# A change to a kernel

A Trainium2 kernel in raw Bass. Each change is traced through the code before it is run; then its result is given, and at the end why.

## The inputs

From the reference program:

~~~python
kernel_name = 'mk_gnn_preln_d2_gnn_r32_57a91c'
~~~

The reference program's inputs, by name, type and shape:

~~~text
x: float32 [50000, 128]
src: int32 [50000]
dst: int32 [50000]
edge_attr_4: float32 [50000, 4]
edge_weight: float32 [50000]
L0_gnn_ln1_g: float32 [128]
L0_gnn_ln1_b: float32 [128]
L0_gnn_Wq: float32 [128, 128]
L0_gnn_bq: float32 [128]
L0_gnn_Wk: float32 [128, 128]
L0_gnn_bk: float32 [128]
L0_gnn_Wv: float32 [128, 128]
L0_gnn_bv: float32 [128]
L0_gnn_We: float32 [128, 4]
L0_gnn_Wskip: float32 [128, 128]
L0_gnn_bskip: float32 [128]
L0_gnn_Wbeta: float32 [1, 384]
L0_gnn_ln2_g: float32 [128]
L0_gnn_ln2_b: float32 [128]
L0_gnn_W1: float32 [512, 128]
L0_gnn_b1: float32 [512]
L0_gnn_W2: float32 [128, 512]
L0_gnn_b2: float32 [128]
L1_gnn_W1_w: float32 [128, 128]
L1_gnn_W1_b: float32 [128]
~~~

## The kernel

This version passes the check below. Parts that the changes do not touch are left out, as marked.

~~~python
from contextlib import ExitStack, contextmanager
import numpy as np
import concourse.bass as bass
from concourse import mybir
F32 = mybir.dt.float32
I32 = mybir.dt.int32
U16 = mybir.dt.uint16
BF16 = mybir.dt.bfloat16
ALU = mybir.AluOpType
ACT = mybir.ActivationFunctionType
AX = mybir.AxisListType
P = 128
D = 128
H = 4
C = D // H
# ... lines 16 to 18 left out
GR = G * P
META = ED + 2
MSG = D + H
ROW0 = MSG + H
ROW1 = D + 1
EPS = 1e-5
NEG = -3.0e38
# ... lines 26 to 38 left out
    for step in range(ways * start):
# ... lines 40 to 43 left out
    for step in range(ways * end, n + depth - 1):
# ... lines 45 to 48 left out
    def mark(self, ins):
        ins.then_inc(self.sem, 1)
        self.k += 1
    def wait(self):
        self.eng.wait_ge(self.sem, self.base + self.k)
    def step(self, ins):
        self.mark(ins)
        self.wait()
def build(nc, x, src, dst, ea, ln1g, ln1b, wq, bq, wk, bk, wv, bv, we, wskip, bskip, wbeta,
          ln2g, ln2b, w1, b1, w2, b2, wl, bl, out):
    N, E = x.shape[0], src.shape[0]
    NGN = -(-N // GR)
    NGE = -(-E // GR)
    TE, EP = NGE * G, NGE * GR
    HI = N // P + 1
    RB = max(r for r in range(1, P + 1) if TE % r == 0)
    NB = TE // RB
    HB = -(-HI // P)
    assert N >= 3 * GR and NGE >= 4 and E % 16 == 0 and N < 65536 and TE <= 512 and HI <= 512
# ... lines 68 to 77 left out
    through_d = dram("through_d", [TE])
# ... lines 79 to 83 left out
    node_row_d = dram("node_row_d", [HI * P], I32)
    dinv_d = dram("dinv_d", [HI * P])
    with ExitStack() as top:
# ... lines 87 to 101 left out
        ident = sb("ident", [P, P])
        tri = sb("tri", [P, P])
        ones = sb("ones", [P, P])
        src_col = sb("src_col", [P, TE], I32)
        dst_col = sb("dst_col", [P, TE], I32)
        lohi = sb("lohi", [P, TE, 2])
        meta = sb("meta", [P, TE, META])
# ... lines 109 to 111 left out
        deg = sb("deg", [P, HI])
# ... lines 113 to 131 left out
        headmap = sb("headmap", [H, D])
        fix_at = sb("fix_at", [RB, NB], I32)
        through = sb("through", [P, TE])
        node_row = sb("node_row", [P, NGN, G], I32)
        dinv = sb("dinv", [P, NGN, G])
        with phase() as (ctx, t, s):
# ... lines 138 to 154 left out
            lohi_i = t("lohi_i", [P, TE, 2], I32)
# ... lines 156 to 174 left out
            thr_set, rows_set = s("thr_set"), s("rows_set")
# ... lines 176 to 300 left out
            with block:
                @block.sync
                def _(sp):
                    nodes_a_sync(sp)
                    sp.wait_ge(rows_set, 3)
# ... lines 306 to 311 left out
                    sp.dma_start(through[:], through_d.unsqueeze(0).broadcast_to([P, TE])).then_inc(thr_in, 16)
# ... lines 313 to 331 left out
                def _(pool):
                    chain = Chain(pool, pool_step)
                    g = nc.gpsimd
                    chain.mark(g.memset(ident[:], 0.0))
# ... lines 336 to 339 left out
                    chain.mark(g.affine_select(out=ident[:], in_=ident[:], compare_op=ALU.not_equal, fill=1.0, base=0,
# ... lines 341 to 350 left out
                def _(dve):
# ... lines 352 to 364 left out
                    v.tensor_copy(d16[:], dstf[:, :, 1:P + 1]).then_inc(rows_set, 1)
# ... lines 366 to 370 left out
                    v.tensor_scalar(pf[:], pf[:], NEG, None, ALU.mult).then_inc(rows_set, 1)
                    v.tensor_scalar(pb[:], pb[:], NEG, None, ALU.mult).then_inc(rows_set, 1)
# ... lines 373 to 415 left out
                    chain.step(v.tensor_tensor(wb_row[:], wb[:, 1, :], wb[:, 2, :], ALU.subtract))
# ... lines 417 to 430 left out
                def _(pe):
# ... lines 432 to 434 left out
                    for b in range(NB):
                        if b >= 2:
                            pe.wait_ge(cols_copied, b - 1)
                        t_.transpose(pbank[b % 2][:, 0:RB], srcf[:, b, :], ident[0:RB, 0:RB])
                        t_.transpose(pbank[b % 2][:, P:P + RB], dstf[:, b, 1:P + 1], ident[0:RB, 0:RB]).then_inc(cols_t, 1)
                    for b in range(NB):
                        if b >= 2:
                            pe.wait_ge(ea_copied, b - 1)
                        for j in range(ED):
                            last = t_.transpose(pbank[2 + b % 2][:, j * P:j * P + RB],
                                                eaw[:, b, :].rearrange("r (e j) -> r e j", j=ED)[:, :, j], ident[0:RB, 0:RB])
# ... lines 446 to 449 left out
                    t_.transpose(pbank[7][0:ED, 0:D], rawe[:], ident[:]).then_inc(we_t, 1)
                    for n in range(8):
                        last = t_.transpose(pbank[4 + n // 4][:, n % 4 * D:(n % 4 + 1) * D], raw[:, n, :], ident[:])
# ... lines 453 to 455 left out
                    for n in range(4):
                        last = t_.transpose(pbank[0][:, n * D:(n + 1) * D], raw2[:, n * D:(n + 1) * D], ident[:])
                    last.then_inc(w_t, 1)
                    t_.transpose(pbank[1][:, 0:D], raw[:, 8, :], ident[:]).then_inc(w_t, 1)
# ... lines 460 to 466 left out
        with phase() as (ctx, t, s):
# ... lines 468 to 475 left out
            alpha = t("alpha", [P, 2, G, H])
            v_sb = t("v_sb", [P, 2, G, D])
            penf_sb, penb_sb = t("penf_sb", [G * H, 2, P]), t("penb_sb", [G * H, 2, P])
            dst_sb = t("dst_sb", [P, 2, GR], U16)
            run_max, seg_max = t("run_max", [G * H, P]), t("seg_max", [G * H, P])
            below, weight = t("below", [G * H, P]), t("weight", [G * H, P])
            msgs = t("msgs", [P, 2, G, MSG])
            same = t("same", [P, 2, G, P])
            is_lo, is_hi = t("is_lo", [P, 2, G, P], BF16), t("is_hi", [P, 2, G, HI], BF16)
# ... lines 485 to 488 left out
            p_alpha, p_back, p_ea = p_small[0:G * H, 0:P], p_small[:, P:P + 2 * G * H], p_small[0:G * META, 256:256 + P]
            gathered = [[s(f"gathered{a}{b}") for b in range(4)] for a in range(2)]
            dst_in, pen_in, stored = ([s(f"{n}{a}") for a in range(2)] for n in ("e0_dst_in", "e0_pen_in", "e0_stored"))
            turned, z_copied, projected, valued, q_ready, scored, v_copied = (s(n) for n in ("turned", "z_copied", "projected", "valued", "q_ready", "scored", "v_copied"))
# ... lines 493 to 501 left out
            with block:
                @block.gpsimd
                def _(pool):
                    def gather(g, slot, use):
# ... lines 506 to 509 left out
                        for u in range(4):
                            at_least(pool, turned, 4 * g + u - 7)
# ... lines 512 to 520 left out
                def _(sp):
                    def half(new, old):
                        if new:
# ... lines 524 to 529 left out
                            for to, of in ((penf_sb, pen_f), (penb_sb, pen_b)):
                                rows = of[bass.ds(g * GR, GR)].rearrange("(t e) -> t e", t=G).unsqueeze(1).broadcast_to([G, H, P])
# ... lines 532 to 542 left out
                def _(pe):
                    t_ = nc.tensor
                    def turn_ea(g, slot, use):
# ... lines 546 to 548 left out
                        t_.transpose(p_ea, metag[:, slot].rearrange("p t j -> p (t j)"), ident[:]).then_inc(ea_turned, 1)
                    def turn(g, slot, use, u):
                        pe.wait_ge(gathered[slot][u], 64 * (use + 1))
                        at_least(pe, z_copied, 4 * g + u - 1)
                        for j, z in enumerate((zs, zd)):
                            for k in range(2):
                                last = t_.transpose(p_tr[u % 2][:, (2 * j + k) * P:(2 * j + k + 1) * P], z[:, slot, 2 * u + k], ident[:])
                        last.then_inc(turned, 1)
# ... lines 557 to 572 left out
                    def count(g, slot, use, u):
                        pe.wait_ge(counted, 4 * g + u + 1)
                        for k in (2 * u, 2 * u + 1):
                            first = isinstance(g, int) and g == 0 and k == 0
                            final = isinstance(g, int) and g == NGE - 1 and k == G - 1
                            last = t_.matmul(p_deg[:, 0:HI], is_lo[:, slot, k], is_hi[:, slot, k], start=first, stop=final)
# ... lines 579 to 585 left out
                    def half(new, old):
# ... lines 587 to 589 left out
                        if old:
                            pe.wait_ge(alpha_ready, old[0] + 1)
                            pe.wait_ge(ea_ready, old[0] + (2 if new else 1))
                            t_.transpose(p_alpha, alpha[:, old[1]].rearrange("p t h -> p (t h)"), ident[:]).then_inc(alpha_turned, 1)
# ... lines 594 to 596 left out
                        if old:
# ... lines 598 to 600 left out
                            t_.transpose(p_back[:, 0:G * H], weight[:], ident[0:G * H, 0:G * H])
                            t_.transpose(p_back[:, G * H:2 * G * H], seg_max[:], ident[0:G * H, 0:G * H]).then_inc(back_turned, 1)
# ... lines 603 to 623 left out
                def _(act):
                    a = nc.scalar
                    def copy_z(g, slot, use, u):
                        act.wait_ge(turned, 4 * g + u + 1)
# ... lines 628 to 636 left out
                    def half(new, old):
# ... lines 638 to 650 left out
                        if old:
                            act.wait_ge(back_turned, g + 1)
                            at_least(act, summed, 4 * (g - 1))
                            a.activation(msgs[:, slot, :, D:MSG], p_back[:, 0:G * H].rearrange("p (t h) -> p t h", t=G), ACT.Copy).then_inc(weights_ready, 1)
                            at_least(act, stored[slot], 16 * use)
                            a.activation(rows_sb[:, slot, :, MSG:ROW0], p_back[:, G * H:2 * G * H].rearrange("p (t h) -> p t h", t=G), ACT.Copy).then_inc(weights_ready, 1)
# ... lines 657 to 674 left out
                def _(dve):
                    v = nc.vector
                    def score(g, slot, use, u):
# ... lines 678 to 684 left out
                        last = v.tensor_reduce(alpha[:, slot, 2 * u:2 * u + 2].rearrange("p t h -> p (t h)"),
                                               prod[:].rearrange("p t (h c) -> p (t h) c", h=H), AX.X, ALU.add)
                        last.then_inc(alpha_ready if u == 3 else prod_ready, 1)
                    def compare(g, slot, use, u):
                        if u == 0:
                            dve.wait_ge(dst_in[slot], 16 * (use + 1))
                            at_least(dve, summed, 4 * (g - 1))
                            at_least(dve, deg_done, 4 * (g - 1))
                        for k in (2 * u, 2 * u + 1):
                            last = v.tensor_scalar(same[:, slot, k], dst_sb[:, slot, k * P:(k + 1) * P], metag[:, slot, k, META - 1:META], None, ALU.is_equal)
                        last.then_inc(same_ready, 1)
                        for k in (2 * u, 2 * u + 1):
                            v.tensor_scalar(is_lo[:, slot, k], iota16[:, 0:P], lohig[:, slot, k, 0:1], None, ALU.is_equal)
                            last = v.tensor_scalar(is_hi[:, slot, k], iota16[:, 0:HI], lohig[:, slot, k, 1:2], None, ALU.is_equal)
                        last.then_inc(counted, 1)
                    def message(g, slot, use, u):
                        if u == 0:
                            dve.wait_ge(weights_ready, 2 * g + 1)
                        dve.wait_ge(v_copied, 4 * g + u + 1)
                        w = msgs[:, slot, 2 * u:2 * u + 2, D:MSG].unsqueeze(3).broadcast_to([P, 2, H, C])
                        v.tensor_tensor(msgs[:, slot, 2 * u:2 * u + 2, 0:D].rearrange("p t (h c) -> p t h c", h=H),
                                        v_sb[:, slot, 2 * u:2 * u + 2].rearrange("p t (h c) -> p t h c", h=H), w, ALU.mult).then_inc(msg_ready, 1)
                    def scan(g, slot, use):
                        dve.wait_ge(alpha_turned, g + 1)
                        dve.wait_ge(pen_in[slot], 32 * (use + 1))
                        at_least(dve, weighted, g)
                        at_least(dve, back_turned, g)
                        v.tensor_tensor_scan(run_max[:], penf_sb[:, slot], p_alpha, NEG, ALU.add, ALU.max).then_inc(scanned, 1)
                        dve.wait_ge(scanned, 3 * g + 1)
                        v.tensor_tensor_scan(seg_max[:, ::-1], penb_sb[:, slot, ::-1], run_max[:, ::-1], NEG, ALU.add, ALU.max).then_inc(scanned, 1)
                        dve.wait_ge(scanned, 3 * g + 2)
                        v.tensor_tensor(below[:], p_alpha, seg_max[:], ALU.subtract).then_inc(scanned, 1)
                    def half(new, old):
                        if new:
                            g, slot, use = new
                            at_least(dve, ea_turned, g - 1)
                            v.tensor_copy(metag[:, slot], meta[:, bass.ds(g * G, G)]).then_inc(meta_ready, 1)
                            v.tensor_copy(lohig[:, slot], lohi[:, bass.ds(g * G, G)]).then_inc(meta_ready, 1)
                        if old:
                            scan(*old)
                            dve.wait_ge(meta_ready, 2 * old[0] + 2)
                            compare(*old, 0)
                        for u in range(4):
                            if new:
                                score(*new, u)
                            if old:
                                message(*old, u)
                                if u < 3:
                                    compare(*old, u + 1)
                    v.memset(wea1[:], 0.0).then_inc(zeroed, 1)
                    v.memset(wea[:], 0.0).then_inc(zeroed, 1)
                    chain = Chain(dve, e0_step)
                    chain.mark(v.memset(ones3[:], 1.0))
                    for row, n, parts, times in ((b2_row[:], D, b2_parts, 4), (bsk_row[0:3, :], D + 1, bsk_parts, 2)):
                        chain.step(v.tensor_copy(part1[:, 0:n], row))
                        chain.step(v.tensor_tensor(rest[:, 0:n], row, part1[:, 0:n], ALU.subtract))
                        chain.step(v.tensor_copy(part2[:, 0:n], rest[:, 0:n]))
                        chain.step(v.tensor_tensor(rest[:, 0:n], rest[:, 0:n], part2[:, 0:n], ALU.subtract))
                        chain.step(v.tensor_copy(part3[:, 0:n], rest[:, 0:n]))
                        chain.step(v.tensor_scalar(mixed3[:, 0:n], part1[:, 0:n], ident[0:3, 0:1], None, ALU.mult))
                        chain.step(v.scalar_tensor_tensor(mixed3[:, 0:n], part2[:, 0:n], ident[0:3, 1:2], mixed3[:, 0:n], ALU.mult, ALU.add))
                        chain.step(v.scalar_tensor_tensor(mixed3[:, 0:n], part3[:, 0:n], ident[0:3, 2:3], mixed3[:, 0:n], ALU.mult, ALU.add))
                        for j in range(times):
                            chain.mark(v.tensor_copy(parts[:, j * n:(j + 1) * n], mixed3[:, 0:n]))
                        chain.wait()
                    pipeline(dve, NGE, 2, half)
                    dve.wait_ge(deg_done, 4 * NGE)
                    v.tensor_copy(deg[:], p_deg[:, 0:HI]).then_inc(prod_ready, 1)
                    dve.wait_ge(prod_ready, 3 * NGE + 1)
        with phase() as (ctx, t, s):
            pbank = [ctx.enter_context(nc.psum_tensor(f"pm{n}", [P, 512], F32)) for n in range(8)]
            first_r, last_r = t("first_r", [RB, NB, ROW0]), t("last_r", [RB, NB, ROW0])
            before_r, joined = t("before_r", [RB, NB, ROW0]), t("joined", [RB, NB, ROW0])
            cum, tot = t("cum", [P, HI]), t("tot", [P, HI])
            none, row_f, dinv_f = t("none", [P, HI]), t("row_f", [P, HI]), t("dinv_f", [P, HI])
            deg1, root, some = t("deg1", [P, HI]), t("root", [P, HI]), t("some", [P, HI])
            row_i, dinv_r = t("row_i", [P, HB, P], I32), t("dinv_r", [P, HB, P])
            msg_t, den_t, max_t = t("msg_t", [D, TE]), t("den_t", [H, TE]), t("max_t", [H, TE])
            stop4, decay, gain = t("stop4", [H, TE]), t("decay", [H, TE]), t("gain", [H, TE])
            msg_c, den_c, max_c = t("msg_c", [D, TE + 1]), t("den_c", [H, TE + 1]), t("max_c", [H, TE + 1])
            top_m, wf, wb_ = t("top_m", [RB, NB, H]), t("wf", [RB, NB, H]), t("wb_", [RB, NB, H])
            part = t("part", [RB, NB, MSG])
            ends_in, tables_out, tables_in, fixed = s("m_ends_in"), s("m_tables_out"), s("m_tables_in"), s("m_fixed")
            pe_t, act_x, dve_s, powed = s("m_pe"), s("m_act"), s("m_dve"), s("m_powed")
            deg_ready, cum_ready, rows_t, rows_set = s("deg_ready"), s("cum_ready"), s("rows_t"), s("m_rows_set")
            turned, copied, exps_in, expanded, back, joined_s = s("m_turned"), s("m_copied"), s("exps_in"), s("expanded"), s("m_back"), s("m_joined")
            chained, floats = s("chained"), s("m_floats")
# ... lines 772 to 777 stand in the diff
                def _(sp):
                    ends = rows0[0:EP, :].rearrange("(b r e) c -> r b e c", b=NB, r=RB)
                    sp.dma_start(first_r[:], ends[:, :, 0, :]).then_inc(ends_in, 16)
                    sp.dma_start(last_r[:], ends[:, :, P - 1, :]).then_inc(ends_in, 16)
                    sp.wait_ge(rows_set, HB)
                    for b in range(HB):
                        n = min(P, HI - b * P)
                        for table, rows in ((node_row_d, row_i), (dinv_d, dinv_r)):
                            sp.dma_start(table[b * P * P:(b * P + n) * P].rearrange("(h l) -> h l", l=P), rows[0:n, b, :]).then_inc(tables_out, 16)
                    sp.wait_ge(tables_out, 32 * HB)
                    load_table(sp, node_row_d, node_row)
                    sp.wait_ge(tables_in, 64)
                @block.gpsimd
                def _(pool):
                    pool.wait_ge(joined_s, 1)
                    for b in range(NB):
                        pool.indirect_dma_start(out=rows0, out_offset=bass.IndirectOffsetOnAxis(ap=fix_at[:, b:b + 1], axis=0),
                                                in_=joined[:, b, :], in_offset=None, bounds_check=EP - 1, oob_is_err=False).then_inc(fixed, 16)
                    pool.wait_ge(fixed, 16 * NB)
                @block.tensor
                def _(pe):
                    t_ = nc.tensor
                    t_.matmul(pbank[0][:, 0:HI], tri[:], deg[:], start=True, stop=True)
                    t_.matmul(pbank[1][:, 0:HI], ones[:], deg[:], start=True, stop=True).then_inc(pe_t, 1)
                    pe.wait_ge(ends_in, 32)
                    for b in range(NB):
                        cols = slice(b * RB, (b + 1) * RB)
                        t_.transpose(pbank[2][:, cols], last_r[:, b, 0:D], ident[0:RB, 0:RB])
# ... lines 806 to 821 stand in the diff
                        at = b % 3 * ROW0
                        o = pbank[b // 3][0:RB, :]
                        t_.transpose(o[:, at:at + D], msg_c[:, cols], ident[:])
                        t_.transpose(o[:, at + D:at + MSG], den_c[:, cols], ident[0:H, 0:H])
                        last = t_.transpose(o[:, at + MSG:at + ROW0], max_c[:, cols], ident[0:H, 0:H])
                    last.then_inc(back, 1)
                @block.scalar
                def _(act):
# ... lines 830 to 843 stand in the diff
                    chain = Chain(dve, dve_s)
# ... lines 845 to 850 stand in the diff
                    chain.step(v.tensor_tensor(tot[:], tot[:], pbank[1][:, 0:HI], ALU.subtract))
                    chain.step(v.tensor_tensor(cum[:], tot[:], pbank[0][:, 0:HI], ALU.add))
                    chain.step(v.scalar_tensor_tensor(cum[:], cum[:], -1.0, some[:], ALU.add, ALU.mult))
                    v.tensor_tensor(cum[:], cum[:], none[:], ALU.add).then_inc(floats, 1)
                    dve.wait_ge(powed, 1)
                    chain.step(v.reciprocal(row_f[:], root[:]))
                    chain.step(v.tensor_tensor(root[:], row_f[:], row_f[:], ALU.mult))
# ... lines 858 to 881 stand in the diff
                    dve.wait_ge(exps_in, 2)
                    chain.wait()
                    v.tensor_tensor_scan(den_c[:, 1:TE + 1], decay[:], den_t[:], 0.0, ALU.mult, ALU.add).then_inc(chained, 1)
# ... lines 885 to 890 stand in the diff
                        chain.mark(v.tensor_copy(before_r[:, b, :], pbank[b // 3][0:RB, at:at + ROW0]))
                    chain.wait()
                    chain.step(v.tensor_tensor(top_m[:], first_r[:, :, MSG:ROW0], before_r[:, :, MSG:ROW0], ALU.max))
                    chain.mark(v.tensor_copy(joined[:, :, MSG:ROW0], top_m[:]))
                    v.tensor_tensor(wf[:], first_r[:, :, MSG:ROW0], top_m[:], ALU.subtract).then_inc(copied, 1)
                    v.tensor_tensor(wb_[:], before_r[:, :, MSG:ROW0], top_m[:], ALU.subtract).then_inc(copied, 1)
                    dve.wait_ge(act_x, 4)
                    for o, rows, w in ((joined, first_r, wf), (part, before_r, wb_)):
                        chain.mark(v.tensor_tensor(o[:, :, D:MSG], rows[:, :, D:MSG], w[:], ALU.mult))
                        for b in range(NB):
                            chain.mark(v.tensor_tensor(o[:, b, 0:D].rearrange("r (h c) -> r h c", h=H), rows[:, b, 0:D].rearrange("r (h c) -> r h c", h=H),
                                                       w[:, b, :].unsqueeze(2).broadcast_to([RB, H, C]), ALU.mult))
                    chain.wait()
                    v.tensor_tensor(joined[:, :, 0:MSG], joined[:, :, 0:MSG], part[:], ALU.add).then_inc(joined_s, 1)
        with phase() as (ctx, t, s):
            ps = lambda name: ctx.enter_context(nc.psum_tensor(name, [P, 512], F32))
            WAYS = 4
            x_sb = t("xb", [P, WAYS, G, D])
            agg = t("agg", [P, 2, G, ROW0])
            at_n = t("at_n", [P, 2, G], I32)
            norm = t("normb", [P, 2, 4, G])
            h_sb, z_sb = t("hb", [P, 2, G, D]), t("zb", [P, G, D])
            z_t = t("ztb", [P, 2, 4, P])
            den, recip, wa_sum = t("den", [P, G, H]), t("recip", [P, G, H]), t("wa_sum", [P, 2, G])
            attn, hat, wa_prod = t("attn", [P, 2, G, D]), t("hat", [P, 2, G, D]), t("wa_prod", [P, G, D])
            diff = t("diff", [P, G, D])
            logit, gate_e, gate_1, gate = t("logit", [P, G]), t("gate_e", [P, G]), t("gate_1", [P, G]), t("gate", [P, G])
            x_l = t("x_l", [P, 2, G, D])
            six2, mv2, var2 = t("six2", [P, G, 6]), t("mv2", [P, G, 2]), t("var2", [P, G])
            six3, mv3, var3 = t("six3", [P, G, 6]), t("mv3", [P, G, 2]), t("var3", [P, G])
            norm2 = t("norm2", [P, 2, 2, G])
            norm3 = t("norm3", [P, 2, 5, G])
            z2, z2_t = t("z2", [P, G, D]), t("z2_t", [P, 2, 4, P])
            act1 = t("act1", [P, 2, 4, 4 * P])
            x_xl = t("x_xl", [P, 2, G, D])
            x1_sb, h2_sb = t("x1b", [P, 2, G, D]), t("h2b", [P, 2, G, ROW1])
            p_zt, p_z2t = ps("p_zt"), ps("p_z2t")
            p_skip = [ps("p_skip0"), ps("p_skip1")]
            p_f1 = [ps("p_f10"), ps("p_f11")]
            p_f2 = [ps("p_f20"), ps("p_f21")]
            S = {n: s("b_" + n) for n in (
                "at_ready tab_ready h_ready z_ready zt_turned zt_copied skipped skip_ready recips attn_ready "
                "wa_ready gate_exp hat_ready xxl_ready xl_ready bn2 var2 rstd2 norm2_ready "
                "gates norm3s z2_ready z2_turned z2_copied f1_done f1_copied f2_done y_ready bn3 var3 rstd3 norm3_ready h2_ready").split()}
            x_in = [s(f"b_x_in{a}") for a in range(WAYS)]
            agg_in, x1_out, h2_out = ([s(f"b_{n}{a}") for a in range(2)] for n in ("agg_in", "x1_out", "h2_out"))
            def flow(eng, half):
                def split(*groups):
                    half(*[(v[0], v[1] % 2, 2 * v[2] + v[1] // 2, v[1], v[2]) if v else None for v in groups])
                pipeline(eng, NGN, 6, split, WAYS)
            block = nc.Block()
            with block:
                @block.sync
                def _(sp):
                    def half(load, prep, gating, mlp, ending, last):
                        if load:
                            g, slot, use, x_slot, x_use = load
                            at_least(sp, S["xxl_ready"], g - WAYS + 1)
                            hold(sp, held)
                            rows = x[bass.ds(first_row(g), GR), :].rearrange("(p t) d -> p t d", t=G)
                            sp.dma_start(x_sb[:, x_slot], rows).then_inc(x_in[x_slot], 16)
                        if ending:
                            g, slot, use, *_ = ending
                            if isinstance(g, int) and g == NGN - 1:
                                sp.wait_ge(x1_out[1 - slot], 16 * ((g - 1) // 2 + 1))
                            sp.wait_ge(S["y_ready"], 2 * g + 2)
                            hold(sp, held)
                            rows = bass.ds(first_row(g), GR)
                            sp.dma_start(x1_table[rows, :].rearrange("(p t) d -> p t d", t=G), x1_sb[:, slot]).then_inc(x1_out[slot], 16)
                        if last:
                            g, slot, use, *_ = last
                            if isinstance(g, int) and g == NGN - 1:
                                sp.wait_ge(h2_out[1 - slot], 16 * ((g - 1) // 2 + 1))
                            sp.wait_ge(S["h2_ready"], g + 1)
                            hold(sp, held)
                            sp.dma_start(h2_table[bass.ds(first_row(g), GR), :].rearrange("(p t) d -> p t d", t=G), h2_sb[:, slot]).then_inc(h2_out[slot], 16)
                    flow(sp, half)
                    for n in range(2):
                        sp.wait_ge(x1_out[n], 16 * ((NGN - n + 1) // 2))
                        sp.wait_ge(h2_out[n], 16 * ((NGN - n + 1) // 2))
# ... lines 971 to 1008 left out
                def _(pe):
                    t_ = nc.tensor
                    def turn_z2(g, slot, q):
                        pe.wait_ge(S["z2_ready"], 2 * g + q + 1)
                        at_least(pe, S["z2_copied"], 2 * g + q)
                        for k in range(4):
                            last = t_.transpose(p_z2t[:, k * P:(k + 1) * P], z2[:, 4 * q + k], ident[:])
                        last.then_inc(S["z2_turned"], 1)
                    def turn_z(g, slot, q):
                        pe.wait_ge(S["z_ready"], 2 * g + q + 1)
                        at_least(pe, S["zt_copied"], 2 * g + q)
                        for k in range(4):
                            last = t_.transpose(p_zt[:, k * P:(k + 1) * P], z_sb[:, 4 * q + k], ident[:])
# ... lines 1022 to 1129 left out
                def _(dve):
                    v = nc.vector
                    def half(load, prep, gating, mlp, ending, last):
# ... lines 1133 to 1144 left out
                        if gating:
                            g, slot, use, *_ = gating
                            dve.wait_ge(S["wa_ready"], 2 * g + 2)
                            for u in range(4):
                                dve.wait_ge(S["skipped"], 4 * g + u + 1)
                                both = p_skip[u % 2][:, 0:2 * (D + 1)].rearrange("p (t c) -> p t c", t=2)
                                v.tensor_tensor(diff[:, 2 * u:2 * u + 2], both[:, :, 0:D], attn[:, slot, 2 * u:2 * u + 2], ALU.subtract)
                                v.tensor_tensor(logit[:, 2 * u:2 * u + 2], both[:, :, D], wa_sum[:, slot, 2 * u:2 * u + 2], ALU.add).then_inc(S["skip_ready"], 1)
                        if prep:
# ... lines 1154 to 1159 left out
                            v.tensor_tensor(attn[:, slot].rearrange("p t (h c) -> p t h c", h=H), agg[:, slot, :, 0:D].rearrange("p t (h c) -> p t h c", h=H),
                                            recip[:].unsqueeze(3).broadcast_to([P, G, H, C]), ALU.mult).then_inc(S["attn_ready"], 1)
# ... lines 1162 to 1216 left out
                        if ending:
# ... lines 1218 to 1221 left out
                            v.tensor_copy(norm3[:, slot, 4], dinv[:, bass.ds(g, 1)].rearrange("p a t -> p (a t)")).then_inc(S["norm3s"], 1)
# ... lines 1223 to 1304 left out
        with phase() as (ctx, t, s):
            pbank = [ctx.enter_context(nc.psum_tensor(f"pn{n}", [P, 512], F32)) for n in range(4)]
            first_r, last_r, joined = t("first1", [RB, NB, ROW1]), t("last1", [RB, NB, ROW1]), t("joined1", [RB, NB, ROW1])
            sum_t, one_t = t("sum_t", [D, TE]), t("one_t", [1, TE])
            sum_c, one_c = t("sum_c", [D, TE + 1]), t("one_c", [1, TE + 1])
            ends_in, turned, copied, chained, back, joined_s, fixed = (s("n_" + n) for n in ("ends_in", "turned", "copied", "chained", "back", "joined", "fixed"))
            block = nc.Block()
            with block:
# ... lines 1313 to 1318 left out
                def _(pe):
                    t_ = nc.tensor
                    pe.wait_ge(ends_in, 32)
                    for b in range(NB):
                        cols = slice(b * RB, (b + 1) * RB)
                        t_.transpose(pbank[0][:, cols], last_r[:, b, 0:D], ident[0:RB, 0:RB])
                        last = t_.transpose(pbank[1][0:1, cols], last_r[:, b, D:ROW1], ident[0:RB, 0:RB])
                    last.then_inc(turned, 1)
                    pe.wait_ge(chained, 2)
                    for b in range(NB):
                        cols, at = slice(b * RB, (b + 1) * RB), b % 3 * ROW1
                        t_.transpose(pbank[2 + b // 3][0:RB, at:at + D], sum_c[:, cols], ident[:])
                        last = t_.transpose(pbank[2 + b // 3][0:RB, at + D:at + ROW1], one_c[:, cols], ident[0:1, 0:1])
                    last.then_inc(back, 1)
                @block.vector
                def _(dve):
                    v = nc.vector
                    dve.wait_ge(turned, 1)
                    v.memset(sum_c[:, 0:1], 0.0)
                    v.memset(one_c[:, 0:1], 0.0)
                    v.tensor_copy(sum_t[:], pbank[0][:, 0:TE])
                    v.tensor_copy(one_t[:], pbank[1][0:1, 0:TE]).then_inc(copied, 1)
                    dve.wait_ge(copied, 1)
                    v.tensor_tensor_scan(sum_c[:, 1:TE + 1], through[:], sum_t[:], 0.0, ALU.mult, ALU.add).then_inc(chained, 1)
                    v.tensor_tensor_scan(one_c[:, 1:TE + 1], through[0:1, :], one_t[:], 0.0, ALU.mult, ALU.add).then_inc(chained, 1)
# ... lines 1344 to 1355 left out
        with phase() as (ctx, t, s):
# ... lines 1357 to 1367 left out
            S = {n: s("c_" + n) for n in (
                "at_ready tab_ready h2_ready mixed_ready hb_ready base_ready turned copied multiplied total_ready leaky_ready out_ready").split()}
# ... lines 1370 to 1372 left out
            with block:
# ... lines 1374 to 1406 left out
                def _(act):
                    a = nc.scalar
                    def half(ahead, new):
# ... lines 1410 to 1418 left out
                        if new:
                            g, slot, use = new
                            for q in range(2):
                                act.wait_ge(S["turned"], 2 * g + q + 1)
                                at_least(act, S["multiplied"], 2 * (g - 1) + q + 1)
                                a.activation(m_t[:, q].rearrange("p a b -> p (a b)"), p_mt[q][:, :], ACT.Copy).then_inc(S["copied"], 1)
                    pipeline(act, NGN, 2, half, WAYS)
                @block.tensor
                def _(pe):
                    t_ = nc.tensor
                    def half(new):
                        g, slot, use = new
                        pe.wait_ge(S["mixed_ready"], g + 1)
                        for q in range(2):
                            at_least(pe, S["copied"], 2 * (g - 1) + q + 1)
                            for k in range(4):
                                last = t_.transpose(p_mt[q][:, k * P:(k + 1) * P], mixed[:, 4 * q + k], ident[:])
                            last.then_inc(S["turned"], 1)
                        for q in range(2):
                            pe.wait_ge(S["copied"], 2 * g + q + 1)
# ... lines 1439 to 1444 left out
                def _(dve):
                    v = nc.vector
                    def half(ahead, new, old):
                        if ahead:
# ... lines 1449 to 1452 left out
                            v.tensor_copy(dinv_g[:, slot], dinv[:, bass.ds(g, 1)].rearrange("p a t -> p (a t)")).then_inc(S["tab_ready"], 1)
                        if new:
# ... lines 1455 to 1457 left out
                            at_least(dve, S["turned"], 2 * g)
# ... lines 1459 to 1496 left out
~~~

## The check

Each version is built for the chip and then run in the instruction-level simulator with its race detector on. The run must end, and the outputs must be finite and agree with the reference within bounds. A version can fail by a data race, a semaphore race, a deadlock, NaN or inf, wrong values, a read of memory that it has not written, or a refusal by the build. The simulator fills memory that was never written with NaN and refuses most reads of bytes that still belong to an earlier tile.

## Change 1, to the kernel above

~~~diff
--- before.py
+++ after.py
@@ -766,12 +766,14 @@
             part = t("part", [RB, NB, MSG])
             ends_in, tables_out, tables_in, fixed = s("m_ends_in"), s("m_tables_out"), s("m_tables_in"), s("m_fixed")
             pe_t, act_x, dve_s, powed = s("m_pe"), s("m_act"), s("m_dve"), s("m_powed")
-            deg_ready, cum_ready, rows_t, rows_set = s("deg_ready"), s("cum_ready"), s("rows_t"), s("m_rows_set")
+            deg_ready, rows_t, rows_set = s("deg_ready"), s("rows_t"), s("m_rows_set")
             turned, copied, exps_in, expanded, back, joined_s = s("m_turned"), s("m_copied"), s("exps_in"), s("expanded"), s("m_back"), s("m_joined")
             chained, floats = s("chained"), s("m_floats")
             def load_table(eng, table, cols):
                 eng.dma_start(cols[:, 0:NGN - 1, :], table[0:(NGN - 1) * GR].rearrange("(g p t) -> p g t", p=P, t=G)).then_inc(tables_in, 16)
                 eng.dma_start(cols[:, NGN - 1, :], table[N - GR:N].rearrange("(p t) -> p t", t=G)).then_inc(tables_in, 16)
+            def turned_rows(b):
+                return pbank[5 if b < 2 else 4][:, b % 2 * 2 * P:(b % 2 + 1) * 2 * P]
             block = nc.Block()
             with block:
                 @block.sync
@@ -806,16 +808,15 @@
                         t_.transpose(pbank[3][0:H, cols], last_r[:, b, D:MSG], ident[0:RB, 0:RB])
                         last = t_.transpose(pbank[4][0:H, cols], last_r[:, b, MSG:ROW0], ident[0:RB, 0:RB])
                     last.then_inc(turned, 1)
-                    for b in range(HB):
-                        n = min(P, HI - b * P)
-                        pe.wait_ge(floats, 2)
-                        if b:
-                            pe.wait_ge(rows_set, b)
-                        t_.transpose(pbank[5][0:n, 0:P], cum[:, b * P:b * P + n], ident[:])
-                        t_.transpose(pbank[5][0:n, P:2 * P], dinv_f[:, b * P:b * P + n], ident[:]).then_inc(rows_t, 1)
                     pe.wait_ge(exps_in, 2)
                     t_.matmul(pbank[6][:, 0:TE], headmap[:], decay[:], start=True, stop=True)
                     t_.matmul(pbank[7][:, 0:TE], headmap[:], gain[:], start=True, stop=True).then_inc(expanded, 1)
+                    pe.wait_ge(floats, 2)
+                    for b in range(HB):
+                        n = min(P, HI - b * P)
+                        t_.transpose(turned_rows(b)[0:n, 0:P], cum[:, b * P:b * P + n], ident[:])
+                        last = t_.transpose(turned_rows(b)[0:n, P:2 * P], dinv_f[:, b * P:b * P + n], ident[:])
+                    last.then_inc(rows_t, 1)
                     pe.wait_ge(chained, 2)
                     for b in range(NB):
                         cols = slice(b * RB, (b + 1) * RB)
@@ -830,14 +831,14 @@
                     a = nc.scalar
                     act.wait_ge(deg_ready, 1)
                     a.activation(root[:], deg1[:], ACT.Sqrt).then_inc(powed, 1)
-                    act.wait_ge(tables_out, 32 * HB)
-                    load_table(act, dinv_d, dinv)
                     act.wait_ge(copied, 2)
                     a.activation(decay[:], decay[:], ACT.Exp, scale=SCALE).then_inc(act_x, 1)
                     a.activation(gain[:], gain[:], ACT.Exp, scale=SCALE).then_inc(act_x, 1)
                     act.wait_ge(copied, 4)
                     a.activation(wf[:], wf[:], ACT.Exp, scale=SCALE).then_inc(act_x, 1)
                     a.activation(wb_[:], wb_[:], ACT.Exp, scale=SCALE).then_inc(act_x, 1)
+                    act.wait_ge(tables_out, 32 * HB)
+                    load_table(act, dinv_d, dinv)
                 @block.vector
                 def _(dve):
                     v = nc.vector
@@ -845,6 +846,19 @@
                     v.tensor_scalar(deg1[:], deg[:], 1.0, None, ALU.max).then_inc(deg_ready, 1)
                     chain.mark(v.tensor_scalar(some[:], deg[:], 0.5, None, ALU.is_gt))
                     chain.mark(v.tensor_scalar(none[:], deg[:], 0.5, float(EP), ALU.is_lt, ALU.mult))
+                    dve.wait_ge(turned, 1)
+                    chain.mark(v.tensor_copy(msg_t[:], pbank[2][:, 0:TE]))
+                    chain.mark(v.tensor_copy(den_t[:], pbank[3][0:H, 0:TE]))
+                    chain.mark(v.tensor_copy(max_t[:], pbank[4][0:H, 0:TE]))
+                    chain.mark(v.memset(msg_c[:, 0:1], 0.0))
+                    chain.mark(v.memset(den_c[:, 0:1], 0.0))
+                    chain.mark(v.memset(max_c[:, 0:1], 0.0))
+                    chain.step(v.tensor_scalar(stop4[:], through[0:H, :], -1.0, -NEG, ALU.add, ALU.mult))
+                    chain.step(v.tensor_tensor_scan(max_c[:, 1:TE + 1], stop4[:], max_t[:], NEG, ALU.add, ALU.max))
+                    chain.mark(v.tensor_tensor(gain[:], max_t[:], max_c[:, 1:TE + 1], ALU.subtract))
+                    chain.step(v.tensor_tensor(decay[:], max_c[:, 0:TE], max_c[:, 1:TE + 1], ALU.subtract))
+                    v.tensor_scalar(decay[:], decay[:], 0.0, None, ALU.min).then_inc(copied, 1)
+                    v.tensor_scalar(gain[:], gain[:], 0.0, None, ALU.min).then_inc(copied, 1)
                     dve.wait_ge(pe_t, 1)
                     chain.step(v.memset(dinv_f[:], 0.0))
                     chain.step(v.tensor_tensor_scan(tot[:], dinv_f[:], pbank[1][:, 0:HI], 0.0, ALU.add, ALU.add))
@@ -858,24 +872,6 @@
                     chain.step(v.scalar_tensor_tensor(root[:], root[:], -0.5, deg1[:], ALU.mult, ALU.mult))
                     chain.step(v.scalar_tensor_tensor(root[:], root[:], 1.5, row_f[:], ALU.add, ALU.mult))
                     v.tensor_tensor(dinv_f[:], root[:], some[:], ALU.mult).then_inc(floats, 1)
-                    for b in range(HB):
-                        n = min(P, HI - b * P)
-                        dve.wait_ge(rows_t, b + 1)
-                        v.tensor_copy(row_i[0:n, b, :], pbank[5][0:n, 0:P])
-                        v.tensor_copy(dinv_r[0:n, b, :], pbank[5][0:n, P:2 * P]).then_inc(rows_set, 1)
-                    dve.wait_ge(turned, 1)
-                    chain.mark(v.tensor_copy(msg_t[:], pbank[2][:, 0:TE]))
-                    chain.mark(v.tensor_copy(den_t[:], pbank[3][0:H, 0:TE]))
-                    chain.mark(v.tensor_copy(max_t[:], pbank[4][0:H, 0:TE]))
-                    chain.mark(v.memset(msg_c[:, 0:1], 0.0))
-                    chain.mark(v.memset(den_c[:, 0:1], 0.0))
-                    chain.mark(v.memset(max_c[:, 0:1], 0.0))
-                    chain.step(v.tensor_scalar(stop4[:], through[0:H, :], -1.0, -NEG, ALU.add, ALU.mult))
-                    chain.step(v.tensor_tensor_scan(max_c[:, 1:TE + 1], stop4[:], max_t[:], NEG, ALU.add, ALU.max))
-                    chain.mark(v.tensor_tensor(gain[:], max_t[:], max_c[:, 1:TE + 1], ALU.subtract))
-                    chain.step(v.tensor_tensor(decay[:], max_c[:, 0:TE], max_c[:, 1:TE + 1], ALU.subtract))
-                    v.tensor_scalar(decay[:], decay[:], 0.0, None, ALU.min).then_inc(copied, 1)
-                    v.tensor_scalar(gain[:], gain[:], 0.0, None, ALU.min).then_inc(copied, 1)
                     dve.wait_ge(act_x, 2)
                     chain.mark(v.tensor_tensor(den_t[:], den_t[:], gain[:], ALU.mult))
                     v.tensor_tensor(decay[:], decay[:], through[0:H, :], ALU.mult).then_inc(exps_in, 2)
@@ -885,6 +881,11 @@
                     dve.wait_ge(expanded, 1)
                     chain.step(v.tensor_tensor(msg_t[:], msg_t[:], pbank[7][:, 0:TE], ALU.mult))
                     v.tensor_tensor_scan(msg_c[:, 1:TE + 1], pbank[6][:, 0:TE], msg_t[:], 0.0, ALU.mult, ALU.add).then_inc(chained, 1)
+                    dve.wait_ge(rows_t, 1)
+                    for b in range(HB):
+                        n = min(P, HI - b * P)
+                        v.tensor_copy(row_i[0:n, b, :], turned_rows(b)[0:n, 0:P])
+                        v.tensor_copy(dinv_r[0:n, b, :], turned_rows(b)[0:n, P:2 * P]).then_inc(rows_set, 1)
                     dve.wait_ge(back, 1)
                     for b in range(NB):
                         at = b % 3 * ROW0
~~~

### Trace

1. Hunks in order.
   - Setup: `cum_ready` goes. `turned_rows(b)` picks `pbank[5]` for b<2, else `pbank[4]`, columns `b % 2 * 2 * P` onward, 256 wide.
   - Tensor: the row transposes of `cum` and `dinv_f` move behind the `headmap` matmuls (banks 6, 7), lose the wait on `rows_set`, and give a single `rows_t`.
   - Scalar: `tables_out` wait and `load_table(act, dinv_d, dinv)` move to the end.
   - Vector, three hunks: the block from `dve.wait_ge(turned, 1)` to the two `copied` increments moves ahead of `pe_t`; the row copies move behind the `msg_c` scan and wait `rows_t` 1.

2. Name removal. Does anything still use `cum_ready`? Every line of this phase is printed, in the listing or the diff, and none names it. A use in a left-out part of another phase cannot be seen, but the semaphore was created for this phase. `turned_rows` is defined in `build` before both engine bodies use it.

3. Indices of `turned_rows`. `HI <= 512`, so HB = ceil(HI/128) is at most 4. b=0: bank 5, columns 0:256. b=1: bank 5, 256:512. b=2: bank 4, 0:256. b=3: bank 4, 256:512. Inside each, 0:P takes `cum` and P:2P takes `dinv_f`, so b=3 ends at column 512, exactly one 2 KiB bank. No two blocks overlap, so dropping the per-b handshake loses no data. Rows are `0:n`, with n = min(128, HI-128b), on writer and reader alike. Last trip at HI=300, b=2: n=44, source columns 256:300, output `[44, 128]`, read `[0:44]`. The copy reads only written bytes.

4. Bits. Several transposes share a bank. The Trainium skill's PSUM page says a clear of the `has_written` bits leaves data alone, so the earlier blocks keep their values; nothing accumulates in banks 4 and 5.

5. Bank 4 reuse. It first receives the max rows: `t_.transpose(pbank[4][0:H, cols], ...)`, read by `chain.mark(v.tensor_copy(max_t[:], pbank[4][0:H, 0:TE]))`. Can the b=2 transpose overwrite them before that read ends? The tensor queue waits `floats` 2. Vector makes the second increment far behind `chain.step(v.tensor_scalar(stop4...))`, which waits for every earlier mark, the `max_t` copy included. The read has completed before the overwrite, and this wait also keeps the two engines out of bank 4 together.

6. Moved Vector block, hazards on the same engine. Marks before `stop4`: some, none, msg_t, den_t, max_t, three memsets. `chain.step(stop4)` waits for all. The `max_c` scan then reads `stop4` and `max_t` safely and is itself a step. `gain` is marked, `decay` is a step, so both `min` instructions read finished data. Column 0 of `max_c`, read by `max_c[:, 0:TE]`, was memset before. `through` is filled in the first phase, before this phase starts. Inputs of the block come from `turned`, which needs `ends_in` 32 from the two DMAs that SP issues first; no other engine gates those.

7. Degree part, now second. `pe_t` is raised by the first matmul pair, ahead of `turned` in the tensor queue. Banks 0 and 1 are written once and remain untouched until the back transposes. `deg1` is read again by `scalar_tensor_tensor(root...)`: is its write finished? `powed` comes from an ACT instruction behind `act.wait_ge(deg_ready, 1)`, and Vector waits `powed`. `some` and `none` are covered by the steps. `dinv_f` is used as a zero source, then rewritten after further steps.

8. Scalar. `Sqrt` gives `powed`; then wait `copied` 2, two Exps on `decay` and `gain`, `act_x` 2. Could `copied` be met by other increments? The third and fourth come only after `back`, which follows `chained` 2, which follows Vector's wait on `act_x` 2, so ACT's first wait is met only by the two `min` increments. Then `copied` 4, `act_x` 4, then `tables_out`.

9. Table load at the end. ACT waits `tables_out` 32*HB and issues two DMAs, each +16 on `tables_in`; SP issues two more and waits 64 = 4*16, so every load has landed before SP leaves the block. At HB=1 SP issues 2 stores, 32 in all; at HB=4, 8 stores, 128 = 32*4. The full count means all data landed. `dinv` is first read in the next phase.

10. Tensor order against Vector order, for a cycle. Vector: copied 2, pe_t, floats 1, powed, floats 2, act_x 2, exps_in, expanded, chained 2, rows_t, rows_set, back. Tensor: pe_t, ends_in, turned, exps_in, expanded, floats, rows_t, chained, back. Tensor's `exps_in` wait needs Vector past `act_x` 2, which needs only `copied` 2. `floats` 2 lies before `exps_in` on Vector, so that wait is already met. `rows_t` needs nothing Vector has yet to give. SP needs `rows_set` HB, given before Vector waits `back`. ACT's last wait needs SP's stores only. The graph is acyclic.

11. Overlap in banks. While the tensor engine transposes into 5 and 4, Vector may be reading 7 and 6: different banks. While Vector copies rows out of 5 and 4, the tensor engine may pass `chained` 2 and write `pbank[b // 3]`. Can b//3 reach 4? TE = NGE*G with TE <= 512. G is 8, as the u loop over 4 with `2*u:2*u+2` shows, so NGE <= 64, and 2*NGE <= 128 divides TE; hence NB <= 4. The banks are 0 and 1. Their last Vector reads were the `tot` and `cum` steps, long before `chained`.

12. Lifetimes of the transposed sources. `cum` has its last write at `floats` 1, `dinv_f` at `floats` 2; no later Vector instruction writes either. `row_i` and `dinv_r` each get a distinct slice `b`. The increment sits on the second copy of each pair, and the Vector queue is strict FIFO per the skill, so the earlier copy precedes it; SP reads after HB increments.

13. Decay and gain as matmul operands. `gain` comes from ACT; Vector's `exps_in` follows its wait on `act_x` 2, so the tensor engine's wait covers it, and `decay` carries the increment of 2 itself. Nobody rewrites either while the matmuls read.

14. Weighing. No fault was met. The riskiest new access is the write of rows b>=2 into `pbank[4]`, previously holding the max rows; `pe.wait_ge(floats, 2)` behind the `stop4` step closes it. Second is the bank 5/4 read beside the back transposes, closed by NB <= 4. The forecast is a pass, with a small remainder for unseen lines.

Verdict before the run: it passes the check (chance of passing: 94 in 100).

### Result

The version passed the check.

## Why change 1 passed

A near version failed with a data race:

~~~text
PsumBankConflict: PSUM bank conflict (core 0): DVE READ(pm0) and the earlier PE WRITE(pm0) both use PSUM bank 0, partitions 0-31, and nothing orders them: the earlier instruction is PE instruction #3799 and engine DVE is only synchronized with PE instructions through #3792.
Prior Instruction I-4167 :  PE Matmult out=[dt.float32@pm0_set+272:[[512, 98], [1, 128]]] in=[dt.float32@ident_set:[[128, 128], [1, 128]], dt.float32@msg_c_set+196:[[393, 128], [1, 98]]] start_tensor_calc=True stop_tensor_calc=True is_transpose=True tile_size=(128, 128) tile_position=(0, 0) 
[cut]
~~~

From that version to this one:

~~~diff
--- before.py
+++ after.py
@@ -767,5 +767,5 @@
             ends_in, tables_out, tables_in, fixed = s("m_ends_in"), s("m_tables_out"), s("m_tables_in"), s("m_fixed")
             pe_t, act_x, dve_s, powed = s("m_pe"), s("m_act"), s("m_dve"), s("m_powed")
-            deg_ready, cum_ready, rows_t, rows_set = s("deg_ready"), s("cum_ready"), s("rows_t"), s("m_rows_set")
+            deg_ready, rows_t, rows_set = s("deg_ready"), s("rows_t"), s("m_rows_set")
             turned, copied, exps_in, expanded, back, joined_s = s("m_turned"), s("m_copied"), s("exps_in"), s("expanded"), s("m_back"), s("m_joined")
             chained, floats = s("chained"), s("m_floats")
@@ -774,5 +774,5 @@
                 eng.dma_start(cols[:, NGN - 1, :], table[N - GR:N].rearrange("(p t) -> p t", t=G)).then_inc(tables_in, 16)
             def turned_rows(b):
-                return pbank[5 if b < 2 else 0][:, b % 2 * 2 * P:(b % 2 + 1) * 2 * P]
+                return pbank[5 if b < 2 else 4][:, b % 2 * 2 * P:(b % 2 + 1) * 2 * P]
             block = nc.Block()
             with block:
~~~

The row copies now come after `chained` reaches 2. That is the increment that lets the tensor engine past `pe.wait_ge(chained, 2)` to the back transposes. From there, nothing orders Vector's reads of `turned_rows(b)` with those writes to `pbank[b // 3]`, so the two must use different banks. The line that keeps them apart is `return pbank[5 if b < 2 else 4]`.

The near version had `else 0`. Its message names a PE transpose writing `pm0` at 272 from `msg_c` at 196. With ROW0 = 136 and RB = 98 that is b = 2: 2·136 = 272 and 2·98 = 196. `msg_c` rows are 393 long, so TE = 392 and NB = 4, and the back transposes use banks 0 and 1 only. The reading instruction is cut. It is likely the `row_i` or `dinv_r` copy of a block b >= 2, the only bank 0 read near there that `back` does not guard. Vector was ordered behind PE only through #3792.

Bank 4 had an earlier user, the max rows. Their copy to `max_t` completes at the `stop4` step, before `floats` 2, which the overwriting transposes wait for.

The rule that two engines must not use one bank × quadrant unordered comes from the message and from the Trainium skill's PSUM page, under which such overlap raises a hardware collision error.

The trace in hindsight. Step 11 decided it: it set Vector's row reads beside the back transposes and bounded `b // 3` through NB <= 4. The message confirms this with NB = 4. Step 5 closed the other use of bank 4. The pass settles, for the simulator, the doubts about the bank 4 reuse and the wait cycle in step 10. Step 11 took G = 8 from the unroll, since the defining line is left out; TE = 392 is divisible by 8 and agrees. Step 2 rested in part on unseen lines, and the successful build settles it. The trace ranked the bank 4 overwrite as riskiest, while the near version broke at the access it ranked second.

To carry over. When PSUM reads are moved behind the increment that releases another engine's next writes, list the banks those writes reach over the whole loop, and check that the moved reads use none of them or that the writes wait for the reads.
